# A change to a kernel

A Trainium2 kernel in raw Bass. Each change is traced through the code before it is run; then its result is given, and at the end why.

## The inputs

From the reference program:

~~~python
kernel_name = 'mk_gnn_resnorm_d2_gnn_r8_10e588'
~~~

The reference program's inputs, by name, type and shape:

~~~text
x: float32 [2500, 256]
src: int32 [82500]
dst: int32 [82500]
edge_type_8: int32 [82500]
edge_weight1: float32 [82500, 1]
L0_gnn_basis: float32 [2, 8, 256, 256]
L0_gnn_coeff: float32 [2, 8, 8]
L0_gnn_bias: float32 [2, 256]
L1_gnn_W_in: float32 [256, 256]
L1_gnn_b_in: float32 [256]
L1_gnn_W_agg: float32 [3, 256, 256]
L1_gnn_W_self: float32 [3, 256, 256]
L1_gnn_b_hid: float32 [3, 256]
L1_gnn_W_out: float32 [256, 256]
L1_gnn_b_out: float32 [256]
~~~

## The kernel

This version passes the check below. Parts that the changes do not touch are left out, as marked.

~~~python
from contextlib import ExitStack
import concourse.bass as bass
from concourse import mybir
F32 = mybir.dt.float32
BF16 = mybir.dt.bfloat16
F32R = mybir.dt.float32r
U8 = mybir.dt.uint8
F16 = mybir.dt.float16
I32 = mybir.dt.int32
ALU = mybir.AluOpType
ACT = mybir.ActivationFunctionType
AX = mybir.AxisListType.X
N = 2500
D = 256
E = 82500
R = 8
T = 645
LASTP = E - (T - 1) * 128
TA = 3
NA = 215
SW = 10
TW = SW * TA
NW = 22
ZC = 144
NB = 320
NS = 8 * NB
JB = 20
PB = 125
CH = 500
NC = 5
NG = 16
NSL = 8
AHEAD = 6
NR = 8
EARLY = 8
SELF = 5
FIRST = 16
WPE = 2
DG = 100
EPS = 1e-5
NCH = 122
TAIL = 12
def edge_rows(t):
    return 128 if t < T - 1 else LASTP
def apply_plan():
    plan = ({}, {})
    for l in range(2):
        for g in range(NW):
            end = min(TW * g + TW, T) - 1
            first, by = (41, 1) if l == 0 and g == 0 else (end + 4, 2) if g < NW - 2 else (end + 3, 1)
            for k in range(10 if l == 0 else 13):
                plan[l].setdefault(first + by * k, []).append((g, k))
    return plan
def adjacency_plan():
    plan, a = {}, 0
    for n in range(2 * T):
        while a < T and n >= 90 + a * 1.5 and not T - 10 <= n < T:
            plan.setdefault(n, []).append(a)
            a += 1
        if n == T - 1:
            while a < 375:
                plan.setdefault("between", []).append(a)
                a += 1
    assert a == T
    return plan
def chores_by(t):
    return min(NCH, sum(1 + (u % 3 == 0) if u < 40 else 1 - u % 2 for u in range(t + 1)))
STEPS = apply_plan()
COUNTS = adjacency_plan()
A_LOADS = [n for n in range(1069, 2 * T) if n % 3 == 0][:JB]
D_SUMS = [n for n in range(1140, 2 * T - 14) if n % 5 == 0][:N // DG]
def take(e, sem, v=1):
    e.wait_ge(sem, v)
    e.sem_clear(sem)
def program(nc, x, ramp, ramp_col, srcT, dstT, etT, wT, large, small, basis, coeff, bias, W_in, b_in, W_agg, W_self,
            b_rows, W_out, b_out, out):
    def dram(name, shape, dt=F32):
        return nc.dram_tensor(name, shape, dt, kind="Internal").ap()
# ... lines 79 to 82 left out
    H = [dram(f"H{i}_", (N, D)) for i in range(4)]
    Adw = Ad.rearrange("d (a b) -> (d a) b", b=NB)
    with ExitStack() as ctx:
        def sb(n, s, d):
            return ctx.enter_context(nc.sbuf_tensor(n, s, d))
        def sem(name):
            return ctx.enter_context(nc.semaphore(name))
        size = {F32: 4, I32: 4, BF16: 2, F16: 2, U8: 1}
        def lay(reg, *items):
            off, got = 0, []
            for shape, dt in items:
                n = 1
                for s in shape:
                    n *= s
                nb = (n * size[dt] + 31) // 32 * 32
                assert off + nb <= reg.shape[1] * 4, (shape, off + nb)
                v = reg[:, off // 4:(off + nb) // 4]
                v = (v if dt == F32 else v.bitcast(dt))[:, 0:n]
                if len(shape) == 2:
                    v = v.rearrange("p (a b) -> p a b", b=shape[1])
                elif len(shape) == 3:
                    v = v.rearrange("p (a b c) -> p a b c", b=shape[1], c=shape[2])
                got.append(v)
                off += nb
            return got
        wts = sb("wts", [128, 8, 2, 256], F32)
        idn = sb("idn", [128, 128], F32)
# ... lines 110 to 135 left out
        flag = sb("flag", [128, 1], I32)
        st = sb("st", [128, 4, 6], F32)
        sm = sb("sm", [128, 4, 4], F32)
        rdeg = sb("rdeg", [128, N], F32)
        hT = sb("hT", [128, 2, N], F32)
        RX = sb("RX", [128, 12800], F32)
        bas0, bas1, W1 = lay(RX, ((8, 2, 256), F32), ((8, 2, 256), F32), ((2, 2048), F32))
        bas = [bas0, bas1]
        A_sb = lay(RX, ((JB, N), U8))[0]
        df, sf, aq, offf, rowf = lay(hT[:, :, :].rearrange("p k n -> p (k n)"), *[((T,), F32)] * 3, ((NA,), F32), ((NB,), F32))
        with ExitStack() as inner:
            RY = inner.enter_context(nc.sbuf_tensor("RY", [128, 20480], F32))
        (Mr, Nr, Aw, Aw8, E2, G, S, Zs, W2, ZA, Ew, Pg, hw, h1w, xw, xT) = lay(
            RY, ((NSL, 128), BF16), ((NSL, NB), BF16), ((4, NB), BF16), ((4, NB), U8), ((2, 128), BF16), ((NG, 256), F32),
            ((NSL, 128), F32), ((2, 256), F32), ((2, 2048), F32), ((2, 16 * ZC), F32), ((2, 128), F32), ((2, 256), F32),
            ((2, 256), F32), ((2, 256), F32), ((2, 256), F32), ((2, 256), F32))
        ZA = ZA.rearrange("p s (q c) -> p s q c", c=ZC)
        diag = [v[:, k, h * 128:(h + 1) * 128] for v in (xw, xT) for k in range(2) for h in range(2)]
        Ar = sb("Ar", [128, NR, CH], F32R)
        hs = sb("hs", [128, JB, 2, 256], F32R)
        agT = sb("agT", [128, 2, 2, CH], F32)
        yb = sb("yb", [128, 4, 256], F32)
        ob = sb("ob", [128, 4, 256], F32)
        x1b = sb("x1b", [128, 4, 256], F32)
        assert EARLY * 512 + NR * CH <= 8512
        bank = [ctx.enter_context(nc.psum_tensor(f"bank{i}", [128, 512], F32)) for i in range(8)]
        s_src, s_dst, s_et, s_wgt, s_base, s_bas0, s_bas1, s_wts = (
            sem("s_" + n) for n in ("src", "dst", "et", "wgt", "base", "bas0", "bas1", "wts"))
        s_iota, s_prep, s_idn, s_zero, s_chk, s_red, s_flag = (
            sem("s_" + n) for n in ("iota", "prep", "idn", "zero", "chk", "red", "flag"))
        s_land = [sem(f"s_land{i}") for i in range(NG)]
        s_sel, s_sum = sem("s_sel"), sem("s_sum")
        s_zs, s_turn, s_za = sem("s_zs"), sem("s_turn"), sem("s_za")
        s_clear, s_carry1, s_prod, s_pg = sem("s_clear"), sem("s_carry1"), sem("s_prod"), sem("s_pg")
        s_hw, s_h1w, s_h1 = sem("s_hw"), sem("s_h1w"), sem("s_h1")
        s_xw = [sem("s_xw0"), sem("s_xw1")]
        s_res, s_bn, s_std, s_rec, s_x1, s_x1d = (sem("s_" + n) for n in ("res", "bn", "std", "rec", "x1", "x1d"))
        s_x1t, s_xT, s_win, s_put = (sem("s_" + n) for n in ("x1t", "xT", "win", "put"))
        s_chore, s_diag, s_w1p, s_w1c = (sem("s_" + n) for n in ("chore", "diag", "w1p", "w1c"))
        s_hot, s_cnt, s_e2, s_carry2, s_aw, s_aw8, s_ad = (sem("s_" + n) for n in ("hot", "cnt", "e2", "carry2", "aw", "aw8", "ad"))
        s_A, s_deg, s_dsum, s_dmax, s_rdeg = (sem("s_" + n) for n in ("A", "deg", "dsum", "dmax", "rdeg"))
        s_node, s_hi, s_lo = sem("s_node"), sem("s_hi"), sem("s_lo")
        s_arA, s_arD, s_agg, s_mean, s_self, s_sum2, s_relu = (
            sem("s_" + n) for n in ("arA", "arD", "agg", "mean", "self", "sum2", "relu"))
        s_x1b = [sem(f"s_x1b{i}") for i in range(4)]
# ... lines 181 to 185 left out
        def sp_setup(e):
            e.dma_start(di[:, :], dstT).then_inc(s_dst, 16)
            e.dma_start(ei[:, :], etT).then_inc(s_et, 16)
            e.dma_start(wgt[:, :], wT).then_inc(s_wgt, 16)
            for i, w in enumerate([W_in, W_agg[0], W_self[0], W_agg[1], W_self[1], W_agg[2], W_self[2], W_out]):
                e.dma_start(wts[:, i, :, :], w.rearrange("(k p) o -> p k o", p=128)).then_inc(s_wts, 16)
            for t_, s_ in ((b1, bias[0:1, :]), (b2, bias[1:2, :]), (bo, b_out)):
                e.dma_start(t_[:, :], s_.to_broadcast([128, 256])).then_inc(s_wts, 16)
            e.dma_start(bT[:, :], b_in).then_inc(s_wts, 16)
        def act_setup(e):
            e.dma_start(si[:, :], srcT).then_inc(s_src, 16)
            e.dma_start(ip[:, :], ramp_col).then_inc(s_iota, 16)
            e.dma_start(rowf, ramp.to_broadcast([128, NB])).then_inc(s_iota, 16)
            e.dma_start(ba2i[:, :], small.to_broadcast([128, NA])).then_inc(s_base, 16)
            e.dma_start(bai[:, :], large.to_broadcast([128, NW])).then_inc(s_base, 16)
            e.dma_start(cf[:, :], coeff.to_broadcast([128, 128])).then_inc(s_bas0, 16)
            e.dma_start(bas0, basis[0].rearrange("b (k p) o -> p b k o", p=128)).then_inc(s_bas0, 16)
            e.dma_start(bas1, basis[1].rearrange("b (k p) o -> p b k o", p=128)).then_inc(s_bas1, 16)
        def rows_of(e, n, table):
            t = n % T
            k = edge_rows(t)
            e.indirect_dma_start(G[0:k, n % NG, :], None, table, bass.IndirectOffsetOnAxis(ap=si[0:k, t:t + 1], axis=0)).then_inc(
                s_land[n % NG], 16)
        def pool_setup(e):
            e.wait_ge(s_src, 16)
            for t in range(FIRST):
                rows_of(e, t, x)
        def dve_setup(e):
            e.memset(eps[:, :], EPS)
            e.memset(zero[:, :], 0.0).then_inc(s_zero, 1)
            e.wait_ge(s_iota, 32)
            e.tensor_scalar(idn[:, :], rowf[:, 0:128], ip[:, 0:1], None, ALU.is_equal).then_inc(s_idn, 1)
            e.tensor_copy(iot[:, :], rowf[:, 0:128])
            e.tensor_copy(iotN[:, :], rowf)
# ... lines 220 to 222 left out
            e.wait_ge(s_prep, 2)
            e.tensor_scalar(ba[:, :], ba[:, :], float(N - 128), None, ALU.min).then_inc(s_prep, 1)
            e.tensor_scalar(ba2[:, :], ba2[:, :], float(N - 16), None, ALU.min).then_inc(s_prep, 1)
            e.wait_ge(s_prep, 4)
            e.memset(ba[:, 0:1], 0.0).then_inc(s_prep, 1)
            e.memset(ba[:, NW - 1:NW], float(N - 128)).then_inc(s_prep, 1)
            e.memset(ba2[:, 0:1], 0.0).then_inc(s_prep, 1)
            e.memset(ba2[:, NA - 1:NA], float(N - 16)).then_inc(s_prep, 1)
            nf = (NW - 1) * SW
            e.wait_ge(s_prep, 8)
            e.tensor_tensor(offf[:, 0:nf].rearrange("p (w t) -> p w t", t=SW), ba2[:, 0:nf].rearrange("p (w t) -> p w t", t=SW),
                            ba[:, 0:NW - 1].unsqueeze(2).to_broadcast([128, NW - 1, SW]), ALU.subtract).then_inc(s_prep, 1)
            e.tensor_scalar(offf[:, nf:NA], ba2[:, nf:NA], ba[:, NW - 1:NW], None, ALU.subtract).then_inc(s_prep, 1)
            e.tensor_tensor(pd1[:, 1:NW], ba[:, 1:NW], ba[:, 0:NW - 1], ALU.subtract).then_inc(s_prep, 1)
            e.tensor_tensor(pd2[:, 1:NA], ba2[:, 1:NA], ba2[:, 0:NA - 1], ALU.subtract).then_inc(s_prep, 1)
            e.wait_ge(s_dst, 16)
            e.tensor_copy(df, di[:, :]).then_inc(s_prep, 1)
            e.wait_ge(s_prep, 13)
            e.tensor_tensor(c1[:, :].rearrange("p (w t) -> p w t", t=TA), df.rearrange("p (w t) -> p w t", t=TA),
                            ba2[:, :].unsqueeze(2).to_broadcast([128, NA, TA]), ALU.subtract).then_inc(s_prep, 1)
            e.tensor_tensor(aq[:, 0:T - 1], df[:, 1:T], df[:, 0:T - 1], ALU.subtract).then_inc(s_prep, 1)
            low = [(offf, 0), (c1[:, :], 0), (pd1[:, 1:NW], 0), (pd2[:, 1:NA], 0), (aq[:, 0:T - 1], 1)]
# ... lines 245 to 263 left out
        def pe_setup(e):
            e.wait_ge(s_idn, 1)
            e.wait_ge(s_chk, 1)
            e.matmul(bank[0][0:1, 0:128], chk[:, 9:10], idn[:, :], start=True, stop=True).then_inc(s_red, 1)
        def row_base(e, ap, top):
            return e.value_load(ap, min_val=0, max_val=top)
        def dve_bases(e):
            e.tensor_copy(bai[:, :], ba[:, :]).then_inc(s_prep, 1)
            e.tensor_copy(off[:, :], offf).then_inc(s_prep, 1)
            e.tensor_scalar(ba2i[:, :], ba2[:, :], 8.0, None, ALU.mult).then_inc(s_prep, 1)
            e.tensor_scalar(pd1[:, 1:NW], pd1[:, 1:NW], -1.0, ip[:, 0:1], ALU.mult, ALU.add).then_inc(s_prep, 1)
            e.tensor_scalar(pd2[:, 1:NA], pd2[:, 1:NA], -8.0, ip[:, 0:1], ALU.mult, ALU.add).then_inc(s_prep, 1)
            e.memset(onef[:, :], 1.0).then_inc(s_prep, 1)
            e.wait_ge(s_prep, 41)
        def pool_fast(e):
            for n in range(FIRST, 2 * T):
                if n >= NG:
                    e.wait_ge(s_sum, n - NG + 1)
                if n == T:
                    e.wait_ge(s_h1, 16 * NW)
                rows_of(e, n, x if n < T else H1)
# ... lines 285 to 315 left out
        def dve_counts(e, a):
            for u in range(0 if a == 0 else a + 2, min(T, a + 3)):
                if u == 0:
                    e.wait_ge(s_chore, 58)
                if u >= NSL:
                    e.wait_ge(s_cnt, u - NSL + 1)
                e.tensor_scalar(Mr[:, u % NSL, :], iotN[:, 0:128], c1[:, u:u + 1], None, ALU.is_equal)
                e.tensor_scalar(Nr[:, u % NSL, :], iotN[:, :], bcol[:, u:u + 1], None, ALU.is_equal).then_inc(s_hot, 1)
            w, i = divmod(a, TA)
            if i == 0 and w > 0:
                if w > 2:
                    e.wait_ge(s_carry2, w - 2)
                e.tensor_scalar(E2[:, w % 2, :], iot[:, :], pd2[:, w:w + 1], None, ALU.is_equal).then_inc(s_e2, 1)
        def dve_degree(e, d):
            if d == 0:
                e.wait_ge(s_A, 16 * JB)
            a = A_sb[0:PB, :, d * DG:(d + 1) * DG].rearrange("p j n -> p n j")
            e.tensor_reduce(rdeg[0:PB, d * DG:(d + 1) * DG], a, AX, ALU.add).then_inc(s_deg, 1)
        def dve_post(e, l, g, k):
            s, gg = g % 2, l * NW + g
            if l == 0 and k == 9:
# ... lines 337 to 340 left out
                e.wait_ge(s_pg, gg + 1)
                e.tensor_tensor(hw[:, s, :], Pg[:, s, :], b1[:, :], ALU.add).then_inc(s_hw, 1)
            if l == 1 and k == 9:
                if g < 2:
# ... lines 345 to 347 left out
                e.wait_ge(s_pg, gg + 1)
                e.tensor_tensor(hw[:, s, :], Pg[:, s, :], b2[:, :], ALU.add).then_inc(s_hw, 1)
                e.wait_ge(s_xw[s], 16 * (g // 2 + 1))
                e.wait_ge(s_hw, gg + 1)
                e.tensor_tensor(hw[:, s, :], hw[:, s, :], xw[:, s, :], ALU.add).then_inc(s_res, 1)
                e.wait_ge(s_res, g + 1)
                e.bn_stats(st[:, s, :], hw[:, s, :]).then_inc(s_bn, 1)
                e.wait_ge(s_bn, 2 * g + 1)
                e.bn_aggr(sm[:, s, 0:2], st[:, s, :]).then_inc(s_bn, 1)
            if l == 1 and k == 10:
# ... lines 358 to 361 left out
                else:
                    e.wait_ge(s_x1d, 16 * (g - 1))
                    e.wait_ge(s_x1t, g - 1)
                e.wait_ge(s_rec, g + 1)
                e.tensor_scalar(h1w[:, s, :], hw[:, s, :], sm[:, s, 0:1], sm[:, s, 3:4], ALU.subtract, ALU.mult).then_inc(s_x1, 1)
        def dve_carry1(e, l, g):
            s, gg = g % 2, l * NW + g
            if gg > 2:
                e.wait_ge(s_prod, gg - 1)
            e.tensor_scalar(Ew[:, s, :], iot[:, :], pd1[:, g:g + 1], None, ALU.is_equal).then_inc(s_carry1, 1)
        def dve_add(e, l, w):
            g, wi = divmod(w, SW)
            wg = l * NA + w
            r = row_base(e, off[0:1, w:w + 1], 127)
            o = ZA[:, g % 2, :, bass.ds(r, 16)]
            if wi == 0:
                e.wait_ge(s_clear, 4 * (l * NW + g + 1))
            else:
                e.wait_ge(s_za, wg)
            e.wait_ge(s_turn, wg + 1)
            e.tensor_tensor(o, o, bank[4 + wg % 2][:, 0:256].rearrange("p (q c) -> p q c", c=16), ALU.add).then_inc(s_za, 1)
        def dve_layer(e, l):
            for t in range(T + (TAIL if l == 0 else 2)):
                n = l * T + t
                for u in range(0 if t == 0 else t + AHEAD - 1, min(T, t + AHEAD)):
                    v = l * T + u
                    if v >= NSL:
                        e.wait_ge(s_sum, v - NSL + 1)
                    if v == 0:
                        e.wait_ge(s_wgt, 16)
                    e.tensor_scalar(S[:, v % NSL, :], iot[:, :], c2[:, u:u + 1], wgt[:, u:u + 1], ALU.is_equal,
                                    ALU.mult).then_inc(s_sel, 1)
                for g, k in STEPS[l].get(t, []):
                    if k == 0 and g > 0:
                        dve_carry1(e, l, g)
                    dve_post(e, l, g, k)
                if t >= 4 and t % TA == 1 and t - 2 < T:
                    dve_add(e, l, (t - 4) // TA)
                if l == 0 and t < T:
                    for i in range(chores_by(t - 1) if t else 0, chores_by(t)):
                        dve_weight(e, i)
                if t < T:
                    for a in COUNTS.get(n, []):
                        dve_counts(e, a)
                    if n in D_SUMS:
                        dve_degree(e, D_SUMS.index(n))
        def act_diag(e, m_):
            if m_ == 0:
                e.wait_ge(s_idn, 1)
                e.wait_ge(s_bas0, 32)
            if m_ >= 8:
                e.wait_ge(s_w1p, m_ - 7)
            e.activation(diag[m_ % 8], idn[:, :], ACT.Copy, scale=cf[:, m_:m_ + 1]).then_inc(s_diag, 1)
        def act_weight(e, n):
            for m_ in range(0 if n == 0 else n + 6, min(8 * WPE, n + 7)):
                act_diag(e, m_)
            r, b = divmod(n, 8)
            if b == 7:
                e.wait_ge(s_w1p, n + 1)
                e.copy(W1[:, :, r * 256:(r + 1) * 256], bank[6 + r % 2][:, :].rearrange("p (k o) -> p k o", o=256)).then_inc(s_w1c, 1)
        def act_clear(e, l, g, k):
            gg = l * NW + g
            if gg > 1:
                e.wait_ge(s_prod, gg - 1)
            o = ZA[:, g % 2, 4 * k:4 * k + 4, :].rearrange("p q c -> p (q c)")
            e.copy(o, zero[:, 0:1].to_broadcast([128, 4 * ZC])).then_inc(s_clear, 1)
        def act_counts(e, a):
            w, i = divmod(a, TA)
# ... lines 430 to 432 left out
            if w == 0:
                e.wait_ge(s_cnt, TA)
            else:
                e.wait_ge(s_carry2, w)
            e.copy(Aw[:, w % 4, :], b[:, 0:NB]).then_inc(s_aw, 1)
            if w >= 4:
                e.wait_ge(s_ad, 16 * (w - 3))
            e.copy(Aw8[:, w % 4, :], b[:, 0:NB]).then_inc(s_aw8, 1)
        def post_bank(g):
            return bank[1] if g < NW - 1 else bank[4]
        def act_post(e, l, g, k):
            s, gg = g % 2, l * NW + g
            if k == 7:
                if gg > 1:
                    e.wait_ge(s_hw, gg - 1)
                e.wait_ge(s_prod, gg + 1)
                e.copy(Pg[:, s, :], bank[0][:, 0:256]).then_inc(s_pg, 1)
            if l == 0 and k == 9:
                if g > 1:
                    e.wait_ge(s_h1, 16 * (g - 1))
                e.wait_ge(s_hw, gg + 1)
                e.activation(h1w[:, s, :], hw[:, s, :], ACT.Relu).then_inc(s_h1w, 1)
            if l == 1 and k == 9:
                e.wait_ge(s_bn, 2 * g + 2)
                e.activation(sm[:, s, 2:3], sm[:, s, 1:2], ACT.Sqrt, bias=eps[:, 0:1]).then_inc(s_std, 1)
            if l == 1 and k == 11:
                if g > 1:
                    e.wait_ge(s_win, g - 1)
                e.wait_ge(s_x1t, g + 1)
                e.copy(xT[:, s, :], post_bank(g)[:, 0:256]).then_inc(s_xT, 1)
            if l == 1 and k == 12:
                if g == 0:
                    e.wait_ge(s_chore, 58)
                r = row_base(e, bai[0:1, g:g + 1], N - 128)
                for mo in range(2):
                    if g > 0 and mo == 0:
                        e.wait_ge(s_put, 2 * g)
                    if mo == 0:
                        e.wait_ge(s_win, g + 1)
                    e.activation(hT[:, mo, bass.ds(r, 128)], post_bank(g)[:, 256 + 128 * mo:384 + 128 * mo], ACT.Identity,
                                 bias=bT[:, mo:mo + 1]).then_inc(s_put, 1)
        def act_layer(e, l):
            for t in range(T + (TAIL if l == 0 else 2)):
                n = l * T + t
                if t == 0:
                    if l == 0:
                        e.wait_ge(s_zero, 1)
                    for k in range(4):
                        act_clear(e, l, 0, k)
                if t % TW in (24, 25, 26, 27) and t // TW + 1 < NW and t < T:
                    act_clear(e, l, t // TW + 1, t % TW - 24)
                if t % TA == TA - 1 and t < T:
                    wg = l * NA + t // TA
                    if wg > 1:
                        e.wait_ge(s_turn, wg - 1)
                    e.wait_ge(s_sum, n + 1)
                    e.copy(Zs[:, wg % 2, :], bank[2 + wg % 2][:, 0:256]).then_inc(s_zs, 1)
                for g, k in STEPS[l].get(t, []):
                    act_post(e, l, g, k)
                if l == 0 and t < 8 * WPE:
                    act_weight(e, t)
                if t < T:
                    for a in COUNTS.get(n, []):
                        act_counts(e, a)
                    if n in A_LOADS:
                        j = A_LOADS.index(n)
                        if j == 0:
                            e.wait_ge(s_ad, 16 * NA)
                            e.wait_ge(s_chore, NCH)
                            e.wait_ge(s_w1p, 8 * WPE)
                            e.wait_ge(s_prod, NW)
                        e.dma_start(A_sb[0:PB, j, :], Ad[j * PB:(j + 1) * PB, 0:N]).then_inc(s_A, 16)
        def pe_weight(e, n):
            r, b = divmod(n, 8)
            e.wait_ge(s_diag, n + 1)
            e.matmul(bank[6 + r % 2][:, :], diag[n % 8], bas0[:, b, :, :].rearrange("p k o -> p (k o)"), start=(b == 0),
                     stop=(b == 7)).then_inc(s_w1p, 1)
        def pe_counts(e, a):
# ... lines 511 to 519 left out
            e.matmul(b[:, 0:NB], Mr[0:k, a % NSL, :], Nr[0:k, a % NSL, :], start=(i == 0),
                     stop=(w == 0 and i == TA - 1)).then_inc(s_cnt, 1)
            if i == TA - 1 and w > 0:
                e.wait_ge(s_e2, w)
                e.wait_ge(s_aw, w)
                e.matmul(b[:, 0:NB], E2[:, w % 2, :], Aw[:, (w - 1) % 4, :], start=False, stop=True).then_inc(s_carry2, 1)
        def pe_apply(e, l, g, k):
            W = (W1, W2)[l]
            s, gg = g % 2, l * NW + g
            if k == 0:
                e.wait_ge(s_za, l * NA + min(NA, SW * (g + 1)))
                if l == 0 and g == 0:
                    e.wait_ge(s_chore, 48)
                    e.wait_ge(s_w1c, WPE)
                if l == 1 and g == 0:
                    e.wait_ge(s_chore, NCH)
                if gg > 0:
                    e.wait_ge(s_pg, gg)
            for q in range(2 * k, 2 * k + 2):
                c, r = divmod(q, 8)
                mm = e.matmul(bank[0][:, 0:256], ZA[:, s, q, 0:128], W[:, c, r * 256:(r + 1) * 256], start=(q == 0),
                              stop=(g == 0 and q == 15))
            if k == 7:
                if g > 0:
                    e.wait_ge(s_carry1, l * (NW - 1) + g)
                    mm = e.matmul(bank[0][:, 0:256], Ew[:, s, :], Pg[:, 1 - s, :], start=False, stop=True)
                mm.then_inc(s_prod, 1)
        def pe_post(e, g, k):
            s, tb = g % 2, post_bank(g)
            if k == 11:
                if g == NW - 1:
                    e.wait_ge(s_za, 2 * NA)
                elif g > 0:
                    e.wait_ge(s_put, 2 * g)
                e.wait_ge(s_x1, g + 1)
                for c in range(2):
                    mm = e.transpose(tb[:, c * 128:(c + 1) * 128], h1w[:, s, c * 128:(c + 1) * 128], idn[:, :])
                mm.then_inc(s_x1t, 1)
            if k == 12:
                e.wait_ge(s_xT, g + 1)
                for mo in range(2):
                    for c in range(2):
                        mm = e.matmul(tb[:, 256 + 128 * mo:384 + 128 * mo], wts[:, 0, c, mo * 128:(mo + 1) * 128],
                                      xT[:, s, c * 128:(c + 1) * 128], start=(c == 0), stop=(c == 1))
                mm.then_inc(s_win, 1)
        def pe_turn(e, l, w):
            wg = l * NA + w
            if wg > 1:
                e.wait_ge(s_za, wg - 1)
            else:
                e.wait_ge(s_idn, 1)
            e.wait_ge(s_zs, wg + 1)
            for c in range(2):
                mm = e.transpose(bank[4 + wg % 2][:, c * 128:(c + 1) * 128], Zs[:, wg % 2, c * 128:(c + 1) * 128], idn[:, :])
            mm.then_inc(s_turn, 1)
        def pe_layer(e, l):
            for t in range(T + (TAIL if l == 0 else 2)):
                n = l * T + t
                if t < T:
                    i, wg, k = t % TA, l * NA + t // TA, edge_rows(t)
                    if i == 0 and wg > 1:
                        e.wait_ge(s_zs, wg - 1)
                    e.wait_ge(s_sel, n + 1)
                    e.wait_ge(s_land[n % NG], 16 * (n // NG + 1))
                    e.matmul(bank[2 + wg % 2][:, 0:256], S[0:k, n % NSL, :], G[0:k, n % NG, :], start=(i == 0),
                             stop=(i == TA - 1)).then_inc(s_sum, 1)
                for g, k in STEPS[l].get(t, []):
                    if k < 8:
                        pe_apply(e, l, g, k)
                    elif l == 1:
                        pe_post(e, g, k)
                if t >= 4 and t % TA == 1 and t - 2 < T:
                    pe_turn(e, l, (t - 4) // TA)
                if l == 0 and t < 8 * WPE:
                    pe_weight(e, t)
                if t < T:
                    for a in COUNTS.get(n, []):
                        pe_counts(e, a)
        def sp_store(e, dst, g, src_, s_stored):
            r = row_base(e, bai[0:1, g:g + 1], N - 128)
            if g > 0:
                e.wait_ge(s_stored, 16 * g)
            e.dma_start(dst[bass.ds(r, 128), :], src_).then_inc(s_stored, 16)
        def sp_counts(e, a):
            w, i = divmod(a, TA)
            if i < TA - 1:
                return
            r = row_base(e, ba2i[0:1, w:w + 1], 8 * (N - 16))
            if w > 0:
                e.wait_ge(s_ad, 16 * w)
            e.wait_ge(s_aw8, w + 1)
            e.dma_start(Adw[bass.ds(r, 128), :], Aw8[:, w % 4, :]).then_inc(s_ad, 16)
        def sp_load_x(e, g):
            r = row_base(e, bai[0:1, g:g + 1], N - 128)
            if g > 1:
                e.wait_ge(s_res, g - 1)
            else:
                e.wait_ge(s_w1p, 8 * WPE)
            e.dma_start(xw[:, g % 2, :], x[bass.ds(r, 128), :]).then_inc(s_xw[g % 2], 16)
        def sp_layer(e, l):
            for t in range(T + (TAIL if l == 0 else 2)):
                n = l * T + t
                for g, k in STEPS[l].get(t, []):
                    if l == 0 and k == 9:
                        e.wait_ge(s_h1w, g + 1)
                        sp_store(e, H1, g, h1w[:, g % 2, :], s_h1)
                    if l == 1 and k == 10:
                        sp_post(e, g)
                if t < T:
                    for a in COUNTS.get(n, []):
                        sp_counts(e, a)
        def sp_post(e, g):
            e.wait_ge(s_x1, g + 1)
            sp_store(e, X1, g, h1w[:, g % 2, :], s_x1d)
            if g + 2 < NW:
                sp_load_x(e, g + 2)
        def converted(n):
            if n < NC * JB:
                return s_arA, n + 1
            if n % 2:
                return s_arA, NC * JB + (n - NC * JB + 1) // 2
            return s_arD, (n - NC * JB) // 2 + 1
        def convert(e, n, on_act):
            l, q = divmod(n, NC * JB)
            c, j = divmod(q, JB)
            if (l == 0 or n % 2 == 1) != on_act:
                return
            if n >= NR:
                e.wait_ge(s_agg, n - NR + 1)
            i_, o = A_sb[0:PB, j, c * CH:(c + 1) * CH], Ar[0:PB, n % NR, :]
            if on_act:
                e.copy(o, i_).then_inc(s_arA, 1)
            else:
                e.tensor_copy(o, i_).then_inc(s_arD, 1)
        def converts(l, c, j):
            n = (l * NC + c) * JB + j
            return range(max(NR, n + 6), min(3 * NC * JB, n + 7)) if j else range(0)
        def blocks_at(l, c, j):
            if l == 0 and c == 0:
                return [(0, j + 3)] if EARLY - 3 <= j < JB - 3 else []
            if c == 0:
                return [(l, JB - 4 + (j - 4) // 2)] if j in (4, 6, 8, 10) else []
            return [(l + 1, j - 2)] if l < 2 and c == NC - 1 and 2 <= j < JB - 2 else []
        def pe_node(e, l, j):
            i, b = l * JB + j, bank[6 + j % 2]
            if l == 0:
                e.wait_ge(s_put, 2 * NW if j >= 4 * (NC - 1) else 2 * (NW - 1))
                if j < 2:
                    e.wait_ge(s_aw8, NA)
                else:
                    e.wait_ge(s_lo, i - 1)
# ... lines 671 to 676 left out
            for k in range(2):
                mm = e.matmul(b[0:PB, 0:256], hT[:, k, j * PB:(j + 1) * PB], wts[:, 1 + 2 * l, k, :], start=(k == 0), stop=(k == 1))
            mm.then_inc(s_node, 1)
        def act_node(e, l, j):
            if l > 0:
                e.wait_ge(s_agg, (l * NC - 1) * JB + j + 1)
            elif j == EARLY:
                e.wait_ge(s_prod, 2 * NW)
            e.wait_ge(s_node, l * JB + j + 1)
            e.copy(hs[0:PB, j, 0, :], bank[6 + j % 2][0:PB, 0:256]).then_inc(s_hi, 1)
        def dve_node(e, l, j):
            if l == 0 and j == EARLY:
                e.wait_ge(s_prod, 2 * NW)
            e.wait_ge(s_hi, l * JB + j + 1)
            e.tensor_tensor(hs[0:PB, j, 1, :], bank[6 + j % 2][0:PB, 0:256], hs[0:PB, j, 0, :].bitcast(F32),
                            ALU.subtract).then_inc(s_lo, 1)
        def pe_degree(e, c):
            rc = rdeg[:, c * CH:(c + 1) * CH]
            if c == 0:
                e.wait_ge(s_deg, N // DG)
                e.wait_ge(s_lo, JB)
            else:
                e.wait_ge(s_dmax, c)
            e.matmul(bank[6][:, 0:CH], onef[0:PB, :], rc[0:PB, :], start=True, stop=True).then_inc(s_dsum, 1)
        def dve_reciprocal(e, c):
            rc = rdeg[:, c * CH:(c + 1) * CH]
            e.wait_ge(s_dsum, c + 1)
            e.tensor_scalar(rc, bank[6][:, 0:CH], 1.0, None, ALU.max).then_inc(s_dmax, 1)
            e.wait_ge(s_dmax, c + 1)
            e.reciprocal(rc, rc).then_inc(s_rdeg, 1)
        def degree_at(l, c, j):
            if l > 0:
                return None
            return 0 if c == 0 and j == 18 else c if c > 0 and j == 1 else None
        def pe_aggregate(e, l, c, j):
            n, i = (l * NC + c) * JB + j, l * NC + c
            bs = (2 * (i % 2), 2 * (i % 2) + 1)
            if j == 0:
                if i == 0:
                    e.wait_ge(s_pg, 2 * NW)
                    e.wait_ge(s_put, 2 * (NW - 1))
                elif i == 1:
                    e.wait_ge(s_zs, 2 * NA)
                else:
                    e.wait_ge(s_mean, 2 * (i - 1))
            e.wait_ge(*converted(n))
            e.wait_ge(s_lo, l * JB + j + 1)
            for mo in range(2):
                for q in range(2):
                    mm = e.matmul(bank[bs[mo]][:, 0:CH], hs[0:PB, j, q, mo * 128:(mo + 1) * 128], Ar[0:PB, n % NR, :],
                                  start=(j == 0 and q == 0), stop=(j == JB - 1 and q == 1))
            mm.then_inc(s_agg, 1)
        def pe_self(e, l, c):
            i = l * NC + c
            if i == 0:
                e.wait_ge(s_za, 2 * NA)
            else:
                e.wait_ge(s_sum2, 2 * i)
# ... lines 735 to 738 left out
            for mo in range(2):
                for k in range(2):
                    mm = e.matmul(bank[4 + mo][:, 0:CH], wts[:, 2 + 2 * l, k, mo * 128:(mo + 1) * 128],
                                  hT[:, k, c * CH:(c + 1) * CH], start=(k == 0), stop=(k == 1))
            mm.then_inc(s_self, 1)
        def dve_mean(e, l, c):
            i, s = l * NC + c, (l * NC + c) % 2
# ... lines 746 to 756 left out
                e.tensor_tensor(agT[:, s, mo, :], bank[4 + mo][:, 0:CH], agT[:, s, mo, :], ALU.add).then_inc(s_sum2, 1)
        def act_combine(e, l, c):
            i, s = l * NC + c, (l * NC + c) % 2
            for mo in range(2):
                e.wait_ge(s_sum2, 2 * i + mo + 1)
                e.activation(hT[:, mo, c * CH:(c + 1) * CH], agT[:, s, mo, :], ACT.Relu,
                             bias=bT[:, 2 + 2 * l + mo:3 + 2 * l + mo]).then_inc(s_relu, 1)
        def out_bank(j):
            return bank[(6, 7, 2, 3)[j % 4] if j >= JB - 4 else 6 + j % 2]
        def sp_load_x1(e, j):
            if j == 0:
                e.wait_ge(s_x1d, 16 * NW)
                e.wait_ge(s_x1t, NW)
            if j >= 4:
                e.wait_ge(s_y, j - 3)
            e.dma_start(x1b[0:PB, j % 4, :], X1[j * PB:(j + 1) * PB, :]).then_inc(s_x1b[j % 4], 16)
        def dve_bias(e, j):
            e.wait_ge(s_x1b[j % 4], 16 * (j // 4 + 1))
            e.tensor_tensor(x1b[0:PB, j % 4, :], x1b[0:PB, j % 4, :], bo[0:PB, :], ALU.add).then_inc(s_bias, 1)
        def pe_output(e, j):
            if j < 2:
                e.wait_ge(s_lo, 3 * JB)
            elif j < JB - 2:
                e.wait_ge(s_y, j - 1)
            else:
                e.wait_ge(s_mean, 2 * (2 * NC + 4))
            e.wait_ge(s_relu, 2 * (2 * NC + j // 4 + 1))
            for k in range(2):
                mm = e.matmul(out_bank(j)[0:PB, 0:256], hT[:, k, j * PB:(j + 1) * PB], wts[:, 7, k, :], start=(k == 0), stop=(k == 1))
            mm.then_inc(s_out, 1)
        def dve_output(e, j):
            s = j % 4
# ... lines 789 to 800 left out
        def act_output(e, j):
            s = j % 4
            e.wait_ge(s_bn, 2 * (NW + j) + 2)
            e.activation(sm[0:PB, s, 2:3], sm[0:PB, s, 1:2], ACT.Sqrt, bias=eps[0:PB, 0:1]).then_inc(s_std, 1)
        def dve_output_end(e, j):
            s = j % 4
            e.wait_ge(s_std, NW + j + 1)
            e.reciprocal(sm[0:PB, s, 3:4], sm[0:PB, s, 2:3]).then_inc(s_rec, 1)
            if j >= 4:
                e.wait_ge(s_od[s], 16 * (j // 4))
            e.wait_ge(s_rec, NW + j + 1)
            e.tensor_scalar(ob[0:PB, s, :], yb[0:PB, s, :], sm[0:PB, s, 0:1], sm[0:PB, s, 3:4], ALU.subtract,
                            ALU.mult).then_inc(s_o, 1)
        def sp_output(e, j):
            e.wait_ge(s_o, j + 1)
            e.dma_start(out[j * PB:(j + 1) * PB, :], ob[0:PB, j % 4, :]).then_inc(s_od[j % 4], 16)
        def out_at(l, c, j):
            i = j - 8
            if l < 2 or c == 0 or i < 0:
                return None, None
            return (4 * (c - 1) + i // 3 if i % 3 == 0 and i < 12 else None), (4 * (c - 1) + i // 3 if i % 3 == 2 else None)
# ... lines 822 to 834 left out
                        if degree_at(l, c, j) is not None:
                            pe_degree(e, c)
                        if j == SELF:
                            pe_self(e, l, c)
                        begun, _ = out_at(l, c, j)
                        if begun is not None:
                            pe_output(e, begun)
                        pe_aggregate(e, l, c, j)
            for j in range(JB - 4, JB):
                pe_output(e, j)
        def act_mean_layers(e):
            last = NW - 1
            e.wait_ge(s_turn, 2 * NA)
            e.wait_ge(s_ad, 16 * NA)
            e.wait_ge(s_A, 16 * JB)
            for n in range(NR):
                convert(e, n, True)
            act_post(e, 1, last, 7)
            for j in range(4):
                act_node(e, 0, j)
            act_post(e, 1, last, 9)
            for j in range(4, EARLY):
                act_node(e, 0, j)
            for l in range(3):
                for c in range(NC):
                    for j in range(JB):
                        for n in converts(l, c, j):
                            convert(e, n, True)
                        if l + c > 0 and j == 2:
                            act_combine(e, l if c else l - 1, c - 1 if c else NC - 1)
                        for m, i in blocks_at(l, c, j):
                            act_node(e, m, i)
                        if l == 0 and c == 0 and j in (2, 4):
                            act_post(e, 1, last, 11 if j == 2 else 12)
                        begun, _ = out_at(l, c, j)
                        if begun is not None:
                            act_output(e, begun)
                    for n in converts(l, c, JB):
                        convert(e, n, True)
            act_combine(e, 2, NC - 1)
            for j in range(JB - 4, JB):
                act_output(e, j)
        def dve_mean_layers(e):
            last = NW - 1
            e.wait_ge(s_turn, 2 * NA)
            e.wait_ge(s_ad, 16 * NA)
            dve_carry1(e, 1, last)
            for j in range(4):
                dve_node(e, 0, j)
            dve_post(e, 1, last, 9)
            for j in range(4, EARLY):
                dve_node(e, 0, j)
            dve_post(e, 1, last, 10)
            for l in range(3):
                for c in range(NC):
                    for j in range(JB):
                        for n in converts(l, c, j):
                            convert(e, n, False)
                        for m, i in blocks_at(l, c, j):
                            dve_node(e, m, i)
                        if degree_at(l, c, j) is not None:
                            dve_reciprocal(e, c)
                        if l == 2 and c == 1 and j == 3:
                            dve_bias(e, 0)
                            dve_bias(e, 1)
                        begun, ended = out_at(l, c, j)
                        if begun is not None:
                            dve_output(e, begun)
                            if begun + 2 < JB:
                                dve_bias(e, begun + 2)
                        if ended is not None:
                            dve_output_end(e, ended)
                    dve_mean(e, l, c)
                    for n in converts(l, c, JB):
                        convert(e, n, False)
            for j in range(JB - 4, JB):
                dve_output(e, j)
                if j + 2 < JB:
                    dve_bias(e, j + 2)
                if j > JB - 4:
                    dve_output_end(e, j - 1)
            dve_output_end(e, JB - 1)
        def sp_mean_layers(e):
            sp_post(e, NW - 1)
            for j in range(4):
                sp_load_x1(e, j)
            for j in range(JB):
                if j + 4 < JB:
                    sp_load_x1(e, j + 4)
                sp_output(e, j)
            for s in range(4):
                e.wait_ge(s_od[s], 16 * (JB // 4))
# ... lines 927 to 933 left out
        def block(ap, k):
            return ap[bass.ds(k * PB, PB), :]
        def settle(e, ins):
            ins.then_inc(k_own, 1)
            e.wait_ge(k_own, 1)
            e.sem_clear(k_own)
        def dve_sums(e, index, key, weight):
            settle(e, e.memset(acc, 0.0))
            with e.Fori(0, T) as t:
                settle(e, e.tensor_copy(ix, index[:, bass.ds(t, 1)]))
                settle(e, e.tensor_copy(dw[:, 0:1], key[:, bass.ds(t, 1)]))
                settle(e, e.tensor_copy(dw[:, 1:2], weight[:, bass.ds(t, 1)]))
                settle(e, e.tensor_tensor(dw[:, 0:1], dw[:, 0:1], base, ALU.subtract))
                e.tensor_scalar(vS, iot[:, :], dw[:, 0:1], dw[:, 1:2], ALU.is_equal, ALU.mult).then_inc(k_ix, 1)
                take(e, k_prod)
                settle(e, e.tensor_tensor(acc[:, 0:256], acc[:, 0:256], bank[0][:, 0:256], ALU.add))
                settle(e, e.tensor_tensor(acc[:, 256:257], acc[:, 256:257], bank[1][:, 0:1], ALU.add))
        def pool_sums(e, table):
            with e.Fori(0, T) as t:
                take(e, k_ix)
                e.indirect_dma_start(vG, None, table, bass.IndirectOffsetOnAxis(ap=ix, axis=0)).then_inc(k_gather, 16)
                e.drain().then_inc(k_rows, 1)
            e.dma_reset(range(k_gather.num, k_gather.num + 1))
            e.sem_clear(k_gather)
        def pe_sums(e):
            with e.Fori(0, T) as t:
                take(e, k_rows)
                e.matmul(bank[0][:, 0:256], vS, vG, start=True, stop=True)
                e.matmul(bank[1][:, 0:1], vS, vone, start=True, stop=True).then_inc(k_prod, 1)
        def pe_turned(e, src_):
            for k in range(2):
                mm = e.transpose(bank[2][:, k * 128:k * 128 + PB], src_[0:PB, k * 128:(k + 1) * 128], idn[0:PB, 0:PB])
            mm.then_inc(k_tr, 1)
        def act_turned(e, dst_):
            take(e, k_tr)
            e.copy(dst_[:, :, 0:PB], bank[2][:, 0:256].rearrange("p (k n) -> p k n", n=128)[:, :, 0:PB]).then_inc(k_ht, 1)
        def pe_product(e, pairs, cols, done):
            last = 2 * len(pairs) - 1
            for i, (h_, w_) in enumerate(pairs):
                for k in range(2):
                    mm = e.matmul(bank[3][0:PB, 0:cols], h_[:, k, 0:PB], w_[:, k, :], start=(i + k == 0), stop=(2 * i + k == last))
            mm.then_inc(done, 1)
        def pe_row(e, W):
            for c in range(4):
                take(e, k_ht if c == 0 else k_cp)
                pe_product(e, [(vh, W[:, :, c * 512:(c + 1) * 512])], 512, k_mm)
        def act_row(e):
            for c in range(4):
                take(e, k_mm)
                e.copy(vrow[0:PB, c * 512:(c + 1) * 512], bank[3][0:PB, :]).then_inc(k_cp if c < 3 else k_row, 1)
        def sp_put(e, dst_, src_, done):
            e.dma_start(dst_, src_).then_inc(k_st, 16)
            take(e, k_st, 16)
            e.sem_inc(done, 1)
        def dve_norm(e, y, o):
            settle(e, e.bn_stats(st[0:PB, 0, :], y[0:PB, :]))
            e.bn_aggr(sm[0:PB, 0, 0:2], st[0:PB, 0, :]).then_inc(k_bn, 1)
            take(e, k_sq)
            settle(e, e.reciprocal(sm[0:PB, 0, 3:4], sm[0:PB, 0, 2:3]))
            e.tensor_scalar(o[0:PB, :], y[0:PB, :], sm[0:PB, 0, 0:1], sm[0:PB, 0, 3:4], ALU.subtract, ALU.mult).then_inc(k_row, 1)
        def act_norm(e):
            take(e, k_bn)
            e.activation(sm[0:PB, 0, 2:3], sm[0:PB, 0, 1:2], ACT.Sqrt, bias=eps[0:PB, 0:1]).then_inc(k_sq, 1)
# ... lines 997 to 1068 left out
        def pool_general(e):
            for table in (T1g, T2g, H[0], H[1], H[2]):
                with e.Fori(0, JB) as k:
                    pool_sums(e, table)
# ... lines 1073 to 1149 left out
        def fits(e):
            e.wait_ge(s_flag, 1)
            return e.value_load(flag[0:1, 0:1], min_val=0, max_val=1)
        @block_.tensor
        def _(e):
            pe_setup(e)
            with e.If(fits(e)):
                pe_layer(e, 0)
                for a in COUNTS["between"]:
                    pe_counts(e, a)
                pe_layer(e, 1)
                pe_mean_layers(e)
            with e.Else():
                pe_general(e)
        @block_.scalar
        def _(e):
            act_setup(e)
            with e.If(fits(e)):
                act_layer(e, 0)
                for a in COUNTS["between"]:
                    act_counts(e, a)
                act_layer(e, 1)
                act_mean_layers(e)
            with e.Else():
                act_general(e)
        @block_.vector
        def _(e):
            dve_setup(e)
            with e.If(fits(e)):
                dve_bases(e)
                dve_layer(e, 0)
                for a in COUNTS["between"]:
                    dve_counts(e, a)
                dve_layer(e, 1)
                dve_mean_layers(e)
            with e.Else():
                dve_general(e)
        @block_.gpsimd
        def _(e):
            pool_setup(e)
            with e.If(fits(e)):
                pool_fast(e)
            with e.Else():
                pool_general(e)
# ... lines 1194 to 1207 left out
def kernel(x, src, dst, edge_type_8, edge_weight1, L0_gnn_basis, L0_gnn_coeff, L0_gnn_bias, L1_gnn_W_in, L1_gnn_b_in,
# ... lines 1209 to 1213 left out
    def tiles(a, pad):
        a = np.asarray(a).reshape(-1)
        a = np.concatenate([a, np.full(T * 128 - E, pad, a.dtype)])
        return np.ascontiguousarray(a.reshape(T, 128).T)
# ... lines 1218 to 1242 left out
    h = {k: nc.dram_tensor("in_" + k, v.shape, mb.dt.from_np(v.dtype), kind="ExternalInput").ap() for k, v in arrays.items()}
    o = nc.dram_tensor("out", (N, D), mb.dt.float32, kind="ExternalOutput").ap()
# ... lines 1245 to 1249 left out
~~~

## The check

Each version is built for the chip and then run in the instruction-level simulator with its race detector on. The run must end, and the outputs must be finite and agree with the reference within bounds. A version can fail by a data race, a semaphore race, a deadlock, NaN or inf, wrong values, a read of memory that it has not written, or a refusal by the build. The simulator fills memory that was never written with NaN and refuses most reads of bytes that still belong to an earlier tile. The race detector takes semaphore waits and drains, with what follows from them, as order. Queue order serves between TensorE's matmuls and transposes, except in the row-tile case below; on another engine it does not order a compute instruction's write after an earlier compute instruction's read, whatever the distance. It also counts as data races, when nothing orders them, two engines on one PSUM bank and 32-partition quadrant, reads included; two matmuls from different row tiles of one tiling mode into one bank and quadrant; and two Pool instructions in which different Q7 cores both read or both write the same 16 partitions, the cores being counted from each operand's start partition. A wait on an engine's compute instruction covers its earlier compute instructions. Most reads of SBUF or PSUM bytes last written under another tensor's name are refused, padding included.

## Change 1, to the kernel above

~~~diff
--- before.py
+++ after.py
@@ -145,9 +145,9 @@
         df, sf, aq, offf, rowf = lay(hT[:, :, :].rearrange("p k n -> p (k n)"), *[((T,), F32)] * 3, ((NA,), F32), ((NB,), F32))
         with ExitStack() as inner:
             RY = inner.enter_context(nc.sbuf_tensor("RY", [128, 20480], F32))
-        (Mr, Nr, Aw, Aw8, E2, G, S, Zs, W2, ZA, Ew, Pg, hw, h1w, xw, xT) = lay(
+        (Mr, Nr, Aw, Aw8, E2, G, S, W2, ZA, Ew, Pg, hw, h1w, xw, xT) = lay(
             RY, ((NSL, 128), BF16), ((NSL, NB), BF16), ((4, NB), BF16), ((4, NB), U8), ((2, 128), BF16), ((NG, 256), F32),
-            ((NSL, 128), F32), ((2, 256), F32), ((2, 2048), F32), ((2, 16 * ZC), F32), ((2, 128), F32), ((2, 256), F32),
+            ((NSL, 128), F32), ((2, 2048), F32), ((2, 16 * ZC), F32), ((2, 128), F32), ((2, 256), F32),
             ((2, 256), F32), ((2, 256), F32), ((2, 256), F32), ((2, 256), F32))
         ZA = ZA.rearrange("p s (q c) -> p s q c", c=ZC)
         diag = [v[:, k, h * 128:(h + 1) * 128] for v in (xw, xT) for k in range(2) for h in range(2)]
@@ -158,14 +158,17 @@
         ob = sb("ob", [128, 4, 256], F32)
         x1b = sb("x1b", [128, 4, 256], F32)
         assert EARLY * 512 + NR * CH <= 8512
-        bank = [ctx.enter_context(nc.psum_tensor(f"bank{i}", [128, 512], F32)) for i in range(8)]
+        pair = [ctx.enter_context(nc.psum_tensor(f"pair{i}", [128, 2, 512], F32)) for i in range(2)]
+        bank = [None if i in (2, 3, 4, 5) else ctx.enter_context(nc.psum_tensor(f"bank{i}", [128, 512], F32)) for i in range(8)]
+        for i in range(4):
+            bank[2 + i] = pair[i % 2][:, i // 2, :]
         s_src, s_dst, s_et, s_wgt, s_base, s_bas0, s_bas1, s_wts = (
             sem("s_" + n) for n in ("src", "dst", "et", "wgt", "base", "bas0", "bas1", "wts"))
         s_iota, s_prep, s_idn, s_zero, s_chk, s_red, s_flag = (
             sem("s_" + n) for n in ("iota", "prep", "idn", "zero", "chk", "red", "flag"))
         s_land = [sem(f"s_land{i}") for i in range(NG)]
         s_sel, s_sum = sem("s_sel"), sem("s_sum")
-        s_zs, s_turn, s_za = sem("s_zs"), sem("s_turn"), sem("s_za")
+        s_za = sem("s_za")
         s_clear, s_carry1, s_prod, s_pg = sem("s_clear"), sem("s_carry1"), sem("s_prod"), sem("s_pg")
         s_hw, s_h1w, s_h1 = sem("s_hw"), sem("s_h1w"), sem("s_h1")
         s_xw = [sem("s_xw0"), sem("s_xw1")]
@@ -373,13 +376,13 @@
             g, wi = divmod(w, SW)
             wg = l * NA + w
             r = row_base(e, off[0:1, w:w + 1], 127)
-            o = ZA[:, g % 2, :, bass.ds(r, 16)]
+            o = ZA[:, g % 2, :, bass.ds(r, 16)].rearrange("p (a b) c -> p a b c", a=2)
             if wi == 0:
                 e.wait_ge(s_clear, 4 * (l * NW + g + 1))
             else:
                 e.wait_ge(s_za, wg)
-            e.wait_ge(s_turn, wg + 1)
-            e.tensor_tensor(o, o, bank[4 + wg % 2][:, 0:256].rearrange("p (q c) -> p q c", c=16), ALU.add).then_inc(s_za, 1)
+            e.wait_ge(s_sum, l * T + min(T, TA * w + TA))
+            e.tensor_tensor(o, o, pair[wg % 2][:, :, 0:128].rearrange("p a (b c) -> p a b c", c=16), ALU.add).then_inc(s_za, 1)
         def dve_layer(e, l):
             for t in range(T + (TAIL if l == 0 else 2)):
                 n = l * T + t
@@ -481,12 +484,6 @@
                         act_clear(e, l, 0, k)
                 if t % TW in (24, 25, 26, 27) and t // TW + 1 < NW and t < T:
                     act_clear(e, l, t // TW + 1, t % TW - 24)
-                if t % TA == TA - 1 and t < T:
-                    wg = l * NA + t // TA
-                    if wg > 1:
-                        e.wait_ge(s_turn, wg - 1)
-                    e.wait_ge(s_sum, n + 1)
-                    e.copy(Zs[:, wg % 2, :], bank[2 + wg % 2][:, 0:256]).then_inc(s_zs, 1)
                 for g, k in STEPS[l].get(t, []):
                     act_post(e, l, g, k)
                 if l == 0 and t < 8 * WPE:
@@ -562,34 +559,26 @@
                         mm = e.matmul(tb[:, 256 + 128 * mo:384 + 128 * mo], wts[:, 0, c, mo * 128:(mo + 1) * 128],
                                       xT[:, s, c * 128:(c + 1) * 128], start=(c == 0), stop=(c == 1))
                 mm.then_inc(s_win, 1)
-        def pe_turn(e, l, w):
-            wg = l * NA + w
-            if wg > 1:
+        def pe_sums_of(e, l, t):
+            n, i, wg, k = l * T + t, t % TA, l * NA + t // TA, edge_rows(t)
+            if i == 0 and wg > 1:
                 e.wait_ge(s_za, wg - 1)
-            else:
-                e.wait_ge(s_idn, 1)
-            e.wait_ge(s_zs, wg + 1)
+            e.wait_ge(s_sel, n + 1)
+            e.wait_ge(s_land[n % NG], 16 * (n // NG + 1))
             for c in range(2):
-                mm = e.transpose(bank[4 + wg % 2][:, c * 128:(c + 1) * 128], Zs[:, wg % 2, c * 128:(c + 1) * 128], idn[:, :])
-            mm.then_inc(s_turn, 1)
+                mm = e.matmul(bank[2 + 2 * c + wg % 2][:, 0:128], G[0:k, n % NG, c * 128:(c + 1) * 128], S[0:k, n % NSL, :],
+                              start=(i == 0), stop=(i == TA - 1))
+            mm.then_inc(s_sum, 1)
         def pe_layer(e, l):
             for t in range(T + (TAIL if l == 0 else 2)):
                 n = l * T + t
                 if t < T:
-                    i, wg, k = t % TA, l * NA + t // TA, edge_rows(t)
-                    if i == 0 and wg > 1:
-                        e.wait_ge(s_zs, wg - 1)
-                    e.wait_ge(s_sel, n + 1)
-                    e.wait_ge(s_land[n % NG], 16 * (n // NG + 1))
-                    e.matmul(bank[2 + wg % 2][:, 0:256], S[0:k, n % NSL, :], G[0:k, n % NG, :], start=(i == 0),
-                             stop=(i == TA - 1)).then_inc(s_sum, 1)
+                    pe_sums_of(e, l, t)
                 for g, k in STEPS[l].get(t, []):
                     if k < 8:
                         pe_apply(e, l, g, k)
                     elif l == 1:
                         pe_post(e, g, k)
-                if t >= 4 and t % TA == 1 and t - 2 < T:
-                    pe_turn(e, l, (t - 4) // TA)
                 if l == 0 and t < 8 * WPE:
                     pe_weight(e, t)
                 if t < T:
@@ -716,7 +705,7 @@
                     e.wait_ge(s_pg, 2 * NW)
                     e.wait_ge(s_put, 2 * (NW - 1))
                 elif i == 1:
-                    e.wait_ge(s_zs, 2 * NA)
+                    e.wait_ge(s_za, 2 * NA)
                 else:
                     e.wait_ge(s_mean, 2 * (i - 1))
             e.wait_ge(*converted(n))
@@ -844,7 +833,7 @@
                 pe_output(e, j)
         def act_mean_layers(e):
             last = NW - 1
-            e.wait_ge(s_turn, 2 * NA)
+            e.wait_ge(s_sum, 2 * T)
             e.wait_ge(s_ad, 16 * NA)
             e.wait_ge(s_A, 16 * JB)
             for n in range(NR):
@@ -876,7 +865,7 @@
                 act_output(e, j)
         def dve_mean_layers(e):
             last = NW - 1
-            e.wait_ge(s_turn, 2 * NA)
+            e.wait_ge(s_sum, 2 * T)
             e.wait_ge(s_ad, 16 * NA)
             dve_carry1(e, 1, last)
             for j in range(4):
~~~

### Trace

1. The diff, hunk by hunk.
   - `lay(RY, ...)` loses `Zs` ((2,256) F32), so every view after `S` starts 512 words lower: `W2`, `ZA`, `Ew`, `Pg`, `hw`, `h1w`, `xw`, `xT`.
   - PSUM: two `pair` tensors of [128,2,512] replace banks 2 to 5. `bank[2..5]` become views of them. `s_zs` and `s_turn` go.
   - `dve_add`: 3-free-dim operands over both banks of a pair, and a wait on `s_sum`.
   - `act_layer`: the `Zs` copy goes with its waits on `s_turn` and `s_sum`.
   - `pe_turn` goes. `pe_sums_of` multiplies G halves by S into two banks.
   - `pe_aggregate` at i == 1 waits for `s_za`.
   - `act_mean_layers` and `dve_mean_layers` wait for `s_sum` 2*T.

2. Bank mapping. For i = 0..3, `pair[i % 2][:, i // 2, :]` gives bank2 = pair0/0, bank3 = pair1/0, bank4 = pair0/1, bank5 = pair1/1. `bank[2 + 2 * c + wg % 2]` gives pair[wg%2] half c, and `dve_add` reads `pair[wg % 2][:, :, 0:128]`. These match. The total is 2*2+4 = 8 banks.

3. Values. Before, (S^T G) was turned by halves, giving feature x 128 at column c*128+col. Now lhsT = G half [k,128] and rhs = S [k,128] give the same matrix directly. Old q = 0..15 in blocks of 16 becomes a*8+b, and `o` is split with a=2 in the same way. Element counts are 2*8*16 = 256 on both sides. Each half has its own bank, so `start=(i == 0)` on one cannot clear the other's bits. For t = 644, k = 82500-82432 = 68 on both operands. The values are right.

4. Operand legality. The add has one PSUM input, fp32, with three free dims, and the tensor_tensor form takes 3-D patterns. The read spans two banks, and the Trainium skill's advanced-details page says trn2 allows one instruction to read several PSUM banks. Legal.

5. Does PE overwrite a pair in use? wg = 2 (t = 6) waits `s_za` 1, the add of wg 0. wg = 100 waits 99, the add of wg 98. wg = 429 waits 428. The DVE add of w waits `s_sum` l*T + min(T, 3w+3): 3, 303, and 1290 for the last. While PE writes one pair, DVE reads the other. `s_sum` is on the second matmul, and PE matmuls complete in order, so G and S slot reuse is covered too.

6. Is there a cycle? The add of w runs at DVE t = 3w+4. Its S production before that needs `s_sum` of at most t-2 = 3w+2. To reuse the pair, PE blocks on that add only at t = 3w+6. For g = 0, `pe_apply` k=0 at t = 41 needs `s_za` 10, whose add runs at t = 31. The last add is at t = 646, inside the T+2 loop. No cycle is seen here.

7. Removed waits in aggregation. Aggregate i=1 uses banks 2 and 3, whose last reader is now the DVE add; `s_za` 2*NA covers it. `pe_self` i=0 uses 4 and 5 and waits for `s_za` 2*NA. Closed for these readers.

8. Memory shared with later tensors. `RY` is opened in `inner`, which closes at once, so `Ar`, `hs`, `agT`, `yb`, `ob`, `x1b` are allocated over it. New word offsets of RY: Mr 0, Nr 512, Aw 1792, Aw8 2432, E2 2752, G 2880, S 6976, W2 8000, ZA 12096, Ew 16704, Pg 16960, hw 17472, h1w 17984, xw 18496, xT 19008 to 19520. Later tensors: Ar 0–4000, hs 4000–14240, agT 14240–16240, yb 16240–17264, ob 17264–18288, x1b 18288–19312.

9. The assert `EARLY * 512 + NR * CH <= 8512` names the old start of W2, which is now 8000. 4096+4000 = 8096, so `hs[:, 7, 1, :]` (7840–8096) covers W2's first 96 words. Can it be written before the last `pe_apply` reads W2? On ACT, `act_post(e, 1, last, 7)` waits `s_prod` 44 before any node. On DVE, nodes 4 to 7 follow `dve_post(e, 1, last, 9)`, which waits `s_pg` 44, and ACT increments that only after `s_prod` 44. DVE nodes 0 to 3 end at word 6048, below W2. The overlap is ordered.

10. `Ar` and the early `hs` over G and S: both engines wait `s_sum` 1290 and `s_ad` 16*NA first. Every matmul that reads G and S is covered.

11. x1b. `sp_load_x1(e, 0)` waits `s_x1d` 16*NW and `s_x1t` NW; loads 1 to 3 follow with no other wait. What lies beneath? Before the change x1b (18288–19312) covered part of hw, all of h1w (18496–19008) and xw up to 19312, with xT starting at 19520. Now it covers h1w from 18288, xw, and xT from 19008. h1w slot 1 is read by the X1 store (`s_x1d` 352) and the transpose (`s_x1t` 22), so it is covered. xw was read by the DVE add before `s_x1` 22, so it is covered.

12. xT. x1b slot 3 is 19056–19312. The last group is g = 21, s = 1, and `xT[:, 1, :]` is 19264–19520. The common words are 19264–19312: `x1b[:, 3, 208:256]` and `xT[:, 1, 0:48]`, on partitions 0 to 124. Who touches these xT bytes last? ACT's `e.copy(xT[:, s, :], post_bank(g)[:, 0:256])` with g = 21 waits `s_x1t` 22 and `s_win` 20. PE's k=12 matmuls then read xT and increment `s_win` to 22.

13. Is anything placed between SP's load and those accesses? SP waits only for `s_x1` 22, `s_x1d` 352 and `s_x1t` 22. It waits on neither `s_xT` nor `s_win`. ACT waits on no `s_x1b`. Both the DMA write and the ACT write are released by the same `s_x1t` 22, with nothing ordering one after the other, and PE's read is equally unordered against the DMA. The order is absent on every schedule. xT slot 0 (19008–19264) is safe: PE's (20, 12) matmuls precede the transpose that gives `s_x1t` 22.

14. Other places: `ob` and `yb` over ZA, Ew, Pg, hw and h1w are written only in the output phase, long after group 21. Whether left-out lines of `pe_mean_layers`, `pe_node` or `dve_mean` name `s_zs` or `s_turn` cannot be seen. The printed SP stream is complete for `sp_post`, `sp_load_x1` and `sp_mean_layers`.

15. Weighing. The arithmetic, pairs and waits of the new sum path hold. The shift by 512 words puts xT under x1b slot 3, while the SP guards cover only h1w's readers. The forecast is a data race between the X1 reload DMA and ACT's write (or PE's read) of `xT[:, 1, :]`. A wrong value or a refused read in `dve_bias` could only follow from that.

Verdict before the run: it fails with a data race (chance of passing: 6 in 100).

### Result

The version failed with a data race.

~~~text
RaceCondition: Single-core race (core 0)
WRITE(x1b) without proper synchronization with prior op READ(RY) which is PE instruction #4365, but this WRITE is only synchronized with PE instructions through #4354. The current op is SDMA packets on HWDGE queue of SP (qSPDynamicHW) engines 0,1,2,3,4 (#299 on engine 0).
Prior Instruction I-8965 :  PE Matmult out=[dt.float32@pair0_set+896:[[1024, 128], [1, 128]]] in=[dt.float32@RY_set+19264:[[20480, 128], [1, 128]], dt.float32@wts_set+128:[[4096, 128], [1, 128]]] start_tensor_calc=True stop_tensor_calc=False tile_size=(128, 128) tile_position=(0, 0) 
Current Instruction I-38665 :  SP DMACopy out=[dt.float32@x1b_set+768:[[1024, 125], [1, 256]]] in=[dt.float32@X1_set+96000:[[256, 125], [1, 256]]] queue=qSPDynamicHW mode=Copy oob_is_err=True cce_op=AluOpType.bypass single_packet=False ant_dge_precooked=True  update:S[s_x1b3]+=16
~~~

## Trying a fix

Steps 12 and 13 found this. x1b_set+768 with X1_set+96000 is load j = 3; RY_set+19264 is `xT[:, 1, :]`, read by group 21's k = 12 matmul (mo = 1, c = 0, pair0_set+896). `sp_load_x1` must wait for `s_win` at NW.

~~~diff
--- before.py
+++ after.py
@@ -756,5 +756,5 @@
             if j == 0:
                 e.wait_ge(s_x1d, 16 * NW)
-                e.wait_ge(s_x1t, NW)
+                e.wait_ge(s_win, NW)
             if j >= 4:
                 e.wait_ge(s_y, j - 3)
~~~

`s_win` reaches 22 only after group 21's last k = 12 matmul, which covers every PE read of `xT` and the transposes, and through `s_xT` ACT's copy. PE needs no X1 reload before that point in the printed lines, so no cycle appears. `ob` now covers `h1w`, yet `dve_bias` waits for the load behind `s_x1d`, so that order holds. Left-out lines of the output phase remain a small risk. Chance of passing: 90 in 100.

The patched version passed the check.

The run confirms that a wait for `s_win` at `NW` orders the X1 reload after both PE's reads and ACT's write of `xT[:, 1, :]`; the patched version was not run on a chip. The patch cures the fault and keeps the whole change. Loads 0 to 2 wait as well, though only slot 3 needed it. The printed lines show no other place to mend.

## Why change 1 failed

A buffer laid over another may be written only after the last reader and writer beneath it, and a semaphore covers only what precedes its increment: `s_x1t` marks the transposes, while the copy into `xT` and the `W_in` matmuls come later. Before the change the layout protected these lines: `xT` began at word 19520, above the end of `x1b` at 19312.

The code allows the same overlap on a chip: the DMA can replace `xT` values, or ACT's copy can replace reloaded `X1` rows. Nothing but semaphore waits orders this DMA against PE and ACT. Whether data is corrupted there was not tried.

The trace in hindsight. The forecast was right, by the true cause. Steps 12 and 13 decided it. The message names PE's read; the race with ACT's write, which step 15 put first, follows from the code but is not in the message. Step 15 is too narrow in saying that the SP guards cover only `h1w`'s readers: by steps 11 and 13 they also cover the reads of `xw` and of `xT` slot 0. The patched version keeps the overlap of `hs` and `W2` from step 9, which supports that step's ordering. Step 14 left open whether unseen lines name removed semaphores; the patched version builds and passes, which settles it.

To carry over. When a view is removed, added or resized in a packed region that later tensors overlay, recompute each later view's offset against each overlay slot. Then check that the wait before each overlay write covers the last reader and writer of the view now beneath it.
